# A change to a kernel

A Trainium2 kernel in raw Bass. Each change is traced through the code before it is run; then its result is given, and at the end why.

## The inputs

From the reference program:

~~~python
kernel_name = 'mk_flamingo_gated_d2_seqx_r4_02cdb5'
~~~

The reference program's inputs, by name, type and shape:

~~~text
x: float32 [16, 256, 256]
ctx_1024: float32 [16, 256, 256]
mask_B_ik0: int32 [16]
g_xattn: float32 [2]
g_ffn: float32 [2]
L0_xattn_Wq: float32 [256, 256]
L0_xattn_Wk: float32 [256, 256]
L0_xattn_Wv: float32 [256, 256]
L0_xattn_bv: float32 [256]
L0_xattn_Wo: float32 [256, 256]
L0_xattn_bo: float32 [256]
L0_ffn_gate_w: float32 [8, 256]
L0_ffn_up_w: float32 [8, 256, 256]
L0_ffn_up_b: float32 [8, 256]
L0_ffn_down_w: float32 [8, 256, 256]
L0_ffn_down_b: float32 [8, 256]
L0_ffn_sh_up_w: float32 [256, 256]
L0_ffn_sh_up_b: float32 [256]
L0_ffn_sh_down_w: float32 [256, 256]
L0_ffn_sh_down_b: float32 [256]
L1_xattn_W_q: float32 [256, 256]
L1_xattn_W_k: float32 [256, 256]
L1_xattn_W_v: float32 [256, 256]
L1_xattn_W_o: float32 [256, 256]
L1_ffn_Wp: float32 [256, 256]
L1_ffn_sim_matrix: float32 [8, 256]
L1_ffn_temperature: float32 []
L1_ffn_W1: float32 [8, 256, 1024]
L1_ffn_b1: float32 [8, 1024]
L1_ffn_W2: float32 [8, 1024, 256]
L1_ffn_b2: float32 [8, 256]
~~~

## The kernel

This version passes the check below. Parts that the changes do not touch are left out, as marked.

~~~python
from contextlib import ExitStack, nullcontext
import concourse.bass as bass
from concourse import mybir
P = 128
F32 = mybir.dt.float32
F32R = mybir.dt.float32r
BF16 = mybir.dt.bfloat16
I32 = mybir.dt.int32
U32 = mybir.dt.uint32
ALU = mybir.AluOpType
ACT = mybir.ActivationFunctionType
AX_X = mybir.AxisListType.X
# ... lines 13 to 15 left out
class Step:
    def __init__(self, pair, off, count):
        self.pair, self.off, self.count = pair, off, count
    def at(self, d):
        return self.pair * 2 + (self.off + d)
# ... lines 21 to 29 left out
def pipeline(eng, step, count, first, last, head, tail, while_below=None):
    for i in range(first, first + head):
        step(Step(0, i, count))
    lo, hi = first + head, last + 1 - tail
# ... lines 34 to 41 left out
def need(eng, sem, value, base=0):
    if isinstance(value, int) and value <= 0:
        return
    eng.wait_ge(sem, value + base)
def wait_apart(eng, sem, value, met, met_value):
    if not isinstance(value, int):
        value = eng.snap(value)
    eng.wait_ge(met, met_value)
    eng.wait_ge(sem, value)
class Resident:
    def __init__(self, nc, ctx, tokens, width):
        def sb(name, shape, dt):
            return ctx.enter_context(nc.sbuf_tensor(name, shape, dt))
        self.x = sb("x_rows", [P, tokens // P, width], F32)
        self.ident = sb("ident", [P, P], F32)
        self.ident16 = sb("ident16", [P, P], BF16)
        self.rows_sent = [[ctx.enter_context(nc.semaphore(f"rows_sent{layer}{n}")) for n in range(2)] for layer in range(2)]
        self.pads_sent = [ctx.enter_context(nc.semaphore(f"pads_sent{layer}")) for layer in range(2)]
        self.y_sent = [[ctx.enter_context(nc.semaphore(f"y_sent{layer}{n}")) for n in range(2)] for layer in range(2)]
        self.tanh_gates = sb("tanh_gates", [P, 4], F32)
        self.pad_rows = sb("pad_rows", [P, TT, ROW], F32)
def clear_semaphores(nc, ctx_sems):
    with nc.Block() as block:
        @block.gpsimd
        def _(pool):
            first = 0
            nums = sorted(s.num for s in ctx_sems)
            for n in range(len(nums)):
                if n + 1 == len(nums) or nums[n + 1] != nums[n] + 1:
                    pool.sem_clear(range(nums[first], nums[n] + 1))
                    first = n + 1
def setup_phase(nc, keep, g_xattn, g_ffn):
    with ExitStack() as ctx:
# ... lines 75 to 79 left out
        def _(sp):
            for n, g in enumerate((g_xattn, g_ffn)):
                row = g.rearrange("(a n) -> a n", a=1)
                sp.dma_start(gates[:, 2 * n:2 * n + 2], row.to_broadcast((P, 2))).then_inc(gates_loaded, 16)
# ... lines 84 to 87 left out
        @block.gpsimd
        def _(pool):
            nc.gpsimd.memset(keep.ident[:], 0.0).then_inc(idents_cleared, 1)
            nc.gpsimd.memset(keep.ident16[:], 0.0).then_inc(idents_cleared, 1)
            pool.wait_ge(idents_cleared, 2)
            for ident in (keep.ident, keep.ident16):
                nc.gpsimd.affine_select(out=ident[:], in_=ident[:], compare_op=ALU.not_equal, fill=1.0,
# ... lines 95 to 107 stand in the diff
    def spare(self, KC, FC):
        def view(tile, c):
            return tile[:].rearrange("p h s -> p (h s)").bitcast(F32R).rearrange("p (c f) -> p c f", c=c)
        return [view(t, KC) for t in self.q], [view(t, FC) for t in self.k]
    def load_w(self, eng, weights):
        for n, w in enumerate(weights):
            eng.dma_start(self.w_rows[:, n], w.rearrange("(c p) d -> p c d", p=P)).then_inc(self.w_loaded, 16)
# ... lines 115 to 125 left out
class Routed:
    def __init__(self, nc, ctx, layer, tokens, D, F):
        tag = f"t{layer}_"
        def sb(name, shape, dt=F32):
            return ctx.enter_context(nc.sbuf_tensor(tag + name, shape, dt))
        tiles = tile_count(tokens) + 2
        self.used_tiles = sb("used_tiles", [P, 1], I32)
        self.tile_expert = sb("tile_expert", [P, 1 + tiles], I32)
        self.tile_group = sb("tile_group", [P, 2 + tiles], I32)
        self.tile_row = sb("tile_row", [P, tiles], I32)
        self.up_bias = sb("up_bias", [P, EXPERTS * F // P])
        self.pad_slot = sb("pad_slot", [P, EXPERTS, TT], U32)
class FirstExpert:
    def __init__(self, nc, ctx, layer, D, F):
        self.up = ctx.enter_context(nc.sbuf_tensor(f"t{layer}_up0", [P, D // P, F], F32))
        self.down = ctx.enter_context(nc.sbuf_tensor(f"t{layer}_down0", [P, F // P, D], F32))
        self.w_loaded = ctx.enter_context(nc.semaphore(f"t{layer}_w_loaded0"))
# ... lines 143 to 145 left out
class ExpertWeights:
    def __init__(self, nc, ctx, layer, D, F, ahead=None):
        tag = f"t{layer}_"
        def sb(name, shape, dt=F32):
            return ctx.enter_context(nc.sbuf_tensor(tag + name, shape, dt))
        def sem(name):
            s = ctx.enter_context(nc.semaphore(tag + name))
            self.all_sems.append(s)
            return s
        self.all_sems = []
        self.ahead = ahead
        if ahead is None:
            self.up = [sb(f"up{n}", [P, D // P, F]) for n in range(2)]
            self.down = [sb(f"down{n}", [P, F // P, D]) for n in range(2)]
            self.w_loaded = [sem(f"w_loaded{n}") for n in range(2)]
        else:
            self.up = [ahead.up, sb("up1", [P, D // P, F])]
            self.down = [ahead.down, sb("down1", [P, F // P, D])]
            self.w_loaded = [ahead.w_loaded, sem("w_loaded1")]
        self.down_bias = sb("down_bias", [P, EXPERTS, D])
        self.bias_loaded = sem("bias_loaded")
# ... lines 167 to 169 left out
    def load_first(self, eng, up_w, down_w, down_b):
# ... lines 171 to 173 left out
        eng.dma_start(self.down_bias[:], row.to_broadcast((P,) + tuple(down_b.shape))).then_inc(self.bias_loaded, 16)
def layer_phase(nc, keep, routed, stacks, layer, x_in, ctx_in, lens, weights, biases, F, up_b, gate, shared, load_experts, xs, x_acc):
    B, S, D = ctx_in.shape
    H, HD = 16, D // 16
    KC, TC = D // P, S // P
    causal = soft = layer == 0
    scale = HD ** -0.5
    PAIRS = ((0, 0), (1, 0), (2, 0), (0, 1), (1, 1), (0, 2))
    STACK = HD * len(PAIRS)
    MASK_ROWS = 0 if causal else 2
    MAX_ROW = STACK + MASK_ROWS
    HH = H // 2
    MP = 2
    VW = 2 * HD
# ... lines 188 to 194 stand in the diff
    tokens = B * S
    R = region_rows(tokens)
    E = EXPERTS
    FC = F // P
    tiles = tile_count(tokens) + 2
    GW = E if soft else D + E
    J = tokens // TS
    all_sems = []
    with ExitStack() as ctx:
        def sb(name, shape, dt=F32):
            return ctx.enter_context(nc.sbuf_tensor(f"a{layer}_" + name, shape, dt))
        def pair(name, shape, dt=F32):
            return [sb(f"{name}{n}", shape, dt) for n in range(2)]
        def rsb(name, shape, dt=F32):
            return ctx.enter_context(nc.sbuf_tensor(f"r{layer}_" + name, shape, dt))
        def sem(name):
            s = ctx.enter_context(nc.semaphore(f"a{layer}_" + name))
            all_sems.append(s)
            return s
        def sems(name):
            return [sem(f"{name}{n}") for n in range(2)]
        def rsem(name):
            s = ctx.enter_context(nc.semaphore(f"r{layer}_" + name))
            all_sems.append(s)
            return s
# ... lines 220 to 226 stand in the diff
        ctx_t = [pair(f"ctx_t{n}_", [P, KC, S], F32R) for n in range(2)]
        stats = sb("stats", [P, TC, 6])
        mean_var = sb("mean_var", [P, TC, 2])
        var_eps = sb("var_eps", [P, TC])
        eps = sb("eps", [P, TC])
        minus_half = sb("minus_half", [P, TC])
        rstd = sb("rstd", [P, TC])
        qk = sb("qk", [P, 2 * KC, S])
        rest = sb("rest", [P, 2 * KC, S])
        parts = pair("parts", [P, 2 * KC, 3, S], BF16)
        row_max = sb("row_max", [P, TC, H])
        max_parts = sb("max_parts", [P, TC, 2, MP, HH], BF16)
        max_t = [pair(f"max_t{half}_", [MP * HH, S], BF16) for half in range(2)]
# ... lines 240 to 246 stand in the diff
            mask_ts = sb("mask_ts", [P, 2, P], BF16)
            bv_rows = sb("bv_rows", [P, KC, GH, 2, HD])
            bv_cols = sb("bv_cols", [P, KC, P])
            bo_rows = sb("bo_rows", [P, D])
        else:
            lens_i = sb("lens_i", [P, B], I32)
            lens_f = sb("lens_f", [P, B])
# ... lines 254 to 333 left out
        scores = [ctx.enter_context(nc.psum_tensor(f"a{layer}_scores{n}", [P, 512], F32)) for n in range(2)]
        scores_t = [ctx.enter_context(nc.psum_tensor(f"a{layer}_scores_t{n}", [P, 512], F32)) for n in range(2)]
        pv = [ctx.enter_context(nc.psum_tensor(f"a{layer}_pv{n}", [P, 512], F32)) for n in range(2)]
# ... lines 337 to 344 left out
        consts_ready = sem("consts_ready")
# ... lines 346 to 380 left out
        scores_done = sem("scores_done")
        maxed = sem("maxed")
        max_hi = sem("max_hi")
        max_ready = sem("max_ready")
        max_turned = sem("max_turned")
        max_t_ready = sem("max_t_ready")
        max_stacked = [sems(f"max_stacked_half{half}_") for half in range(2)]
# ... lines 388 to 394 stand in the diff
        r_loaded = rsem("loaded")
        r_consts_step = rsem("consts_step")
        r_consts_ready = rsem("consts_ready")
        prep_turned = rsem("prep_turned")
        prep_copied = rsem("prep_copied")
        sim_step = rsem("sim_step")
        prep_done = rsem("prep_done")
# ... lines 402 to 434 left out
            sh_up_done = rsem("sh_up_done")
            sh_bent = rsem("sh_bent")
            sh_hidden_ready = rsem("sh_hidden_ready")
            sh_down_done = rsem("sh_down_done")
            sh_added = rsem("sh_added")
        x_tiles = x_in.rearrange("b (c p) d -> b p c d", p=P)
        ctx_tiles = ctx_in.rearrange("b (c p) d -> b p c d", p=P)
        acc_tiles = x_acc[0:tokens, :].rearrange("(b c p) d -> b p c d", c=TC, p=P)
        N_CONSTS = 2 if causal else 1
        N_READY = 8 if causal else 1
        N_LOADS = 6 if soft else 4
        SHARES = 5 if soft else 2
        STACK_DMAS = 2 * len(PAIRS) + (0 if causal else 1)
        GATE_AT, O_AT, V_AT, RANK_AT, CTX_AT = (1 if soft else 2, 4, 6, 9, 12)
        FIRST, LAST, HEAD, TAIL = -3, B + 1, B + 5, 0
        def w_view(w, n):
            return w[:, n].rearrange("p c (o d h) -> p (c o) d h", o=KC, d=HD) if n < 2 else w[:, n].rearrange("p c d -> p (c d)")
        def stage_view(n):
            return stage[n % 2][:].rearrange("p (c h d) -> p c d h", c=KC * KC, d=HD) if n < 2 else stage[n % 2][:]
# ... lines 454 to 458 left out
        def _(sp):
            if causal:
                stacks.load_w(sp, weights)
# ... lines 462 to 464 left out
            if not causal:
                for n in range(2):
                    ones = stacks.ones_row[:].unsqueeze(1).to_broadcast((2, H, S))
                    sp.dma_start(q_stack[n][STACK:STACK + 2, :, :], ones).then_inc(q_ones_set, 16)
            if causal:
                bv, bo = biases
                sp.dma_start(ctx_rows[1][:, 0], bv.rearrange("(a d) -> a d", a=1).to_broadcast((P, D))).then_inc(consts_loaded, 16)
                sp.dma_start(bo_rows[:], bo.rearrange("(a d) -> a d", a=1).to_broadcast((P, D))).then_inc(consts_loaded, 16)
            else:
                sp.dma_start(lens_i[:], lens.rearrange("(a n) -> a n", a=1).to_broadcast((P, B))).then_inc(consts_loaded, 16)
            sp.dma_start(up_b_rows[:], up_b.rearrange("e (c p) -> (e c) p", p=P)).then_inc(r_loaded, 16)
            if soft:
# ... lines 477 to 481 left out
                sp.dma_start(sh_down_bias[:], sh_down_b.rearrange("(a d) -> a d", a=1).to_broadcast((P, D))).then_inc(r_loaded, 16)
            else:
# ... lines 484 to 486 left out
                sp.dma_start(temp[:], temperature.rearrange("(a d) -> a d", a=1).to_broadcast((P, 1))).then_inc(r_loaded, 16)
            sp.wait_ge(consts_ready, N_READY)
            if causal:
# ... lines 490 to 494 left out
            def step(i):
# ... lines 496 to 501 left out
                if i.has(2):
                    p = i.par(2)
                    need(sp, parts_ready, i.at(2) + 1)
                    for half in range(2):
                        need(sp, scores_t_done, i.at(0) * H + HH * (half + 1))
                        hs = slice(half * HH, half * HH + HH)
                        at = 0
                        for q, k in PAIRS:
                            sp.dma_start(q_stack[p][at:at + HD, hs, :], parts[p][:, half, q, :]).then_inc(stacked[half][p], 16)
                            sp.dma_start(k_stack[p][at:at + HD, hs, :], parts[p][:, KC + half, k, :]).then_inc(stacked[half][p], 16)
                            at += HD
                        if not causal:
                            need(sp, mask_done, i.at(2) + 1)
                            row = mask_row[p][STACK:STACK + 2, :].unsqueeze(1).to_broadcast((2, HH, S))
                            sp.dma_start(k_stack[p][STACK:STACK + 2, hs, :], row).then_inc(stacked[half][p], 16)
# ... lines 517 to 527 left out
        def _(pool):
            if causal:
                for n in range(2):
                    nc.gpsimd.memset(q_stack[n][STACK:P, :, :], 1.0).then_inc(ones_filled, 1)
                nc.gpsimd.memset(stacks.ones_row[:], 1.0).then_inc(ones_filled, 1)
# ... lines 533 to 535 left out
            if causal:
# ... lines 537 to 555 left out
            nc.gpsimd.memset(var_eps[:], 1.0).then_inc(consts_ready, 1)
            def rstd_of(b):
# ... lines 558 to 561 left out
                if causal:
# ... lines 563 to 565 left out
                    nc.gpsimd.tensor_tensor(x_rows(b), x_rows(b), bo_rows[:].unsqueeze(1).to_broadcast((P, TC, D)), ALU.add).then_inc(x_biased, 1)
            rstd_of(0)
            if causal:
# ... lines 569 to 584 left out
            if causal:
                nc.gpsimd.iota(pad_rows[:, :, D + 1], pattern=[[P, TT]], base=tokens, channel_multiplier=1,
                               allow_small_or_imprecise_dtypes=True).then_inc(r_consts_step, 1)
            pool.wait_ge(r_consts_step, 5 if causal else 4)
            nc.gpsimd.memset(r_rstd[:], 1.0).then_inc(r_consts_ready, 1)
            if not causal:
# ... lines 591 to 606 left out
            def bias_x(i):
# ... lines 608 to 611 left out
                nc.gpsimd.tensor_tensor(x_rows(b), x_rows(b), sh_down_bias[:].unsqueeze(1).to_broadcast((P, TC, D)), ALU.add).then_inc(sh_x_biased, 1)
# ... lines 613 to 617 left out
            def mark_mask(p):
                nc.gpsimd.tensor_scalar(mask_row[p][:], iota_t[:], len_now[:, 0:1], neg_col[:, 0:1], ALU.is_ge, ALU.mult).then_inc(mask_done, 1)
            def send_rows(i):
                b, p = i.at(-2), i.par(-2)
                wait_apart(pool, rows_ready, b + 1, consts_ready, 1)
# ... lines 623 to 627 left out
            def step(i):
# ... lines 629 to 632 left out
                if not causal and i.has(3):
# ... lines 634 to 636 left out
                if not causal and i.has(3):
# ... lines 638 to 643 left out
                if not causal and i.has(3):
# ... lines 645 to 650 left out
                    rstd_of(i.at(4))
                if i.has(-2):
                    send_rows(i)
            pipeline(pool, step, B, FIRST, LAST, HEAD, TAIL)
            for n in range(2):
                pool.wait_ge(rows_sent[n], 16 * 2 * TC * B // 2)
        @block.vector
# ... lines 658 to 667 stand in the diff
                for m in range(KC):
                    src = ctx_rows[1][:, 0, m * P:(m + 1) * P].rearrange("p (half n d) -> p half n d", half=2, d=HD)
                    for half in range(2):
                        last = nc.vector.tensor_copy(bv_rows[:, m, :, half, :], src[:, half])
                last.then_inc(bv_spread, 1)
            else:
                nc.vector.tensor_copy(lens_f[:], lens_i[:]).then_inc(bo_gated, 1)
# ... lines 675 to 684 left out
            def ln_apply(b, p):
                dve.wait_ge(rstd_done, b + 1)
                need(dve, xn_turned, b - 1)
                for c in range(TC):
                    last = nc.vector.tensor_scalar(xn[p][:, c, :], keep.x[:, b * TC + c, :], mean_var[:, c, 0:1],
                                                   rstd[:, c:c + 1], ALU.subtract, ALU.mult)
                last.then_inc(xn_ready, 1)
            dve.wait_ge(w_loaded, 64 * (layer + 1))
            for c in range(KC):
                for m in range(KC):
                    src = w_rows[:, 3, c, m * P:(m + 1) * P].rearrange("p (half n d) -> p half n d", half=2, d=HD)
# ... lines 696 to 705 left out
            if causal:
# ... lines 707 to 709 left out
                nc.vector.tensor_scalar(bo_rows[:], bo_rows[:], keep.tanh_gates[:, gate_col:gate_col + 1], None, ALU.mult).then_inc(bo_gated, 1)
            dve.wait_ge(r_consts_ready, 1)
            dve.wait_ge(r_loaded, 16 * N_LOADS)
            if soft:
                nc.vector.tensor_scalar(sh_down[:], sh_down[:], 0.5, None, ALU.mult)
                nc.vector.tensor_scalar(sh_down_bias[:], sh_down_bias[:], keep.tanh_gates[:, ffn_gate_col:ffn_gate_col + 1], None,
                                        ALU.mult).then_inc(prep_done, 1)
            else:
                dve.wait_ge(sim_step, 3)
                nc.vector.tensor_scalar(sim_unit[:], sim_rows[:], sim_rnorm[:, 0:1], None, ALU.mult).then_inc(sim_step, 1)
                nc.vector.reciprocal(temp_recip[:], temp[:]).then_inc(prep_done, 1)
                dve.wait_ge(prep_done, 1)
            def evac_k(i):
                b, p = i.at(2), i.par(2)
                need(dve, part_rest, b)
                dve.wait_ge(valid_done, b + 1)
# ... lines 726 to 741 stand in the diff
                if causal:
                    dve.wait_ge(x_biased, b + 1)
                at = x_rows(b).rearrange("p c d -> p (c d)")
                nc.vector.scalar_tensor_tensor(out=at, in0=stage[1][:], scalar=keep.tanh_gates[:, gate_col:gate_col + 1],
                                               in1=at, op0=ALU.mult, op1=ALU.add).then_inc(x_updated, 1)
            def evac_v(i):
# ... lines 748 to 754 stand in the diff
                dve.wait_ge(hi_done, i.at(3) + 1)
                nc.vector.tensor_tensor(lo, bank[:], hi.bitcast(F32), ALU.subtract).then_inc(ready, 1)
            def row_maxima(i, h):
                dve.wait_ge(scores_done, i.at(1) * H + h + 1)
                bank = scores[h % 2]
                if causal:
                    need(dve, maxed, i.at(1) * H + h - 1)
                    for c, cols in ((0, slice(0, P)), (1, slice(P, 3 * P))):
                        last = nc.vector.tensor_tensor_reduce(masked[h % 2][:, cols], bank[:, cols], mask_st[:].rearrange("p n t -> p (n t)")[:, cols],
                                                              1.0, -3e38, ALU.add, ALU.max, row_max[:, c, h:h + 1])
                    last.then_inc(maxed, 1)
                else:
                    nc.vector.reduce_max(row_max[:, :, h], bank[:].rearrange("p (c t) -> p c t", c=TC), AX_X).then_inc(maxed, 1)
            def split_max(i, half):
                b = i.at(1)
                n = 2 * b + half + 1
                hs = slice(half * HH, half * HH + HH)
                dve.wait_ge(maxed, b * H + HH * (half + 1))
                need(dve, max_turned, n - 2)
                nc.vector.tensor_scalar(max_parts[:, :, half, 0, :], row_max[:, :, hs], -1.0, None, ALU.mult).then_inc(max_hi, 1)
                dve.wait_ge(max_hi, n)
                nc.vector.scalar_tensor_tensor(out=max_parts[:, :, half, 1, :], in0=row_max[:, :, hs], scalar=-1.0,
                                               in1=max_parts[:, :, half, 0, :], op0=ALU.mult, op1=ALU.subtract).then_inc(max_ready, 1)
            def route_stats(i):
                b = i.at(-1)
                wait_apart(dve, x_updated, b + 1, consts_ready, 1)
# ... lines 781 to 783 left out
            def route_mean(i):
                wait_apart(dve, r_stats_done, i.at(-1) + 1, consts_ready, 1)
# ... lines 786 to 788 left out
            def route_apply(i):
# ... lines 790 to 792 left out
                for c in range(TC):
                    last = nc.vector.tensor_scalar(rows[p][:, 0, c, 0:D], keep.x[:, b * TC + c, :], r_mean_var[:, c, 0:1],
                                                   r_rstd[:, c:c + 1], ALU.subtract, ALU.mult)
# ... lines 796 to 799 left out
            def scale_scores(i):
                dve.wait_ge(gate_copied, i.at(-2) + 1)
                dve.wait_ge(rnorm_done, i.at(-2) + 1)
                for c in range(TC):
                    last = nc.vector.tensor_scalar(gate_scores[:, c, :], raw_scores[:, c, :], proj_rnorm[:, c:c + 1], temp_recip[:, 0:1], ALU.mult, ALU.mult)
                last.then_inc(scores_ready, 1)
            def pick_top(i):
                wait_apart(dve, gate_copied if soft else scores_ready, i.at(-2) + 1, consts_ready, 1)
# ... lines 808 to 810 left out
            def pick_index(i):
                b = i.at(-2)
                wait_apart(dve, top_done, b + 1, consts_ready, 1)
# ... lines 814 to 816 left out
                nc.vector.tensor_tensor(below_top[:], top[:], top[:, :, 0:1].to_broadcast((P, TC, E)), ALU.subtract).then_inc(below_done, 1)
# ... lines 818 to 820 left out
            def mark_chosen(i):
                b = i.at(-2)
                dve.wait_ge(index_f_done, b + 1)
                nc.vector.tensor_tensor(one_hot[:].rearrange("p k c e -> p (k c) e"),
                                        expert_iota[:].unsqueeze(1).to_broadcast((P, 2 * TC, E)),
                                        top_index_f[:].rearrange("p k c -> p (k c)").unsqueeze(2).to_broadcast((P, 2 * TC, E)),
# ... lines 827 to 829 left out
            def sum_shares(i):
# ... lines 831 to 833 left out
                if soft:
                    nc.vector.reduce_sum(exp_sum[:], exps[:], AX_X).then_inc(share_step, 1)
                    dve.wait_ge(share_step, steps + 1)
                    nc.vector.reciprocal(exp_recip[:], exp_sum[:]).then_inc(share_step, 1)
                    dve.wait_ge(share_step, steps + 2)
                    nc.vector.tensor_tensor(share[:], exps[:, :, 0:2], exp_recip[:].unsqueeze(2).to_broadcast((P, TC, 2)), ALU.mult).then_inc(share_step, 1)
                else:
                    nc.vector.tensor_tensor(share_sum[:], exps[:, :, 0], exps[:, :, 1], ALU.add).then_inc(share_step, 1)
            def weigh_rows(i):
# ... lines 843 to 849 left out
                nc.vector.reciprocal(share_recip[:], share_sum[:]).then_inc(share_step, 1)
                dve.wait_ge(share_step, steps + SHARES)
                halves = share if soft else exps
                nc.vector.scalar_tensor_tensor(out=rows[p][:, :, :, D].rearrange("p k c -> p c k"), in0=halves[:, :, 0:2],
                                               scalar=keep.tanh_gates[:, ffn_gate_col:ffn_gate_col + 1],
                                               in1=share_recip[:].unsqueeze(2).to_broadcast((P, TC, 2)), op0=ALU.mult, op1=ALU.mult)
                nc.vector.tensor_copy(rows[p][:, :, :, D + 1], token_ids[:, bass.ds(b * TC, TC)].unsqueeze(1).to_broadcast((P, 2, TC))).then_inc(rows_ready, 1)
            def place_rows(i):
# ... lines 858 to 860 left out
                nc.vector.tensor_tensor(place[:], stage[1][:, 0:TC * E].rearrange("p (c e) -> p c e", c=TC),
                                        next_row[:].unsqueeze(1).to_broadcast((P, TC, E)), ALU.add).then_inc(placed, 1)
                dve.wait_ge(placed, b + 1)
                nc.vector.tensor_tensor(next_row[:], next_row[:], stage[1][:, TC * E:TC * E + E], ALU.add).then_inc(counted, 1)
                nc.vector.tensor_tensor(place_of[:].rearrange("p k c e -> p k (c e)"), one_hot[:].rearrange("p k c e -> p k (c e)"),
                                        place[:].rearrange("p c e -> p (c e)").unsqueeze(1).to_broadcast((P, 2, TC * E)), ALU.mult).then_inc(place_picked, 1)
# ... lines 867 to 872 left out
            def bend_hidden(i):
# ... lines 874 to 876 left out
                nc.vector.scalar_tensor_tensor(out=flat[0], in0=flat[1], scalar=1.0, in1=flat[0],
                                               op0=ALU.add, op1=ALU.mult).then_inc(sh_hidden_ready, 1)
            def add_shared(i):
                b = i.at(-2)
                dve.wait_ge(sh_down_done, b + 1)
                dve.wait_ge(sh_x_biased, b + 1)
                at = x_rows(b).rearrange("p c d -> p (c d)")
                nc.vector.scalar_tensor_tensor(out=at, in0=stage[1][:], scalar=keep.tanh_gates[:, ffn_gate_col:ffn_gate_col + 1],
# ... lines 885 to 893 stand in the diff
                    if h == 12 and i.has(4):
                        dve.wait_ge(stats_done, i.at(4) + 1)
                    if i.has(1):
                        row_maxima(i, h)
                    if h == GATE_AT + 1 and not soft and i.has(-2):
                        floor_ss(i)
                    if h == GATE_AT + 2 and i.has(-2):
# ... lines 901 to 913 left out
                    if not causal and h == V_AT + 1 and i.has(1):
# ... lines 915 to 930 left out
                        sum_slots(i)
                    if h == CTX_AT + 1 and i.has(3):
                        turned_lo(i, ctx_t, stage[1], ctx_hi_done, ctx_t_ready)
                    if h == 12 and i.has(4):
                        ln_mean(i.at(4))
                    if h == 12 and soft and i.has(-2):
                        bend_hidden(i)
# ... lines 938 to 949 stand in the diff
                    add_shared(i)
            pipeline(dve, step, B, FIRST, LAST, HEAD, TAIL)
            steps = [0]
            def tail_step(ins):
                steps[0] += 1
                ins.then_inc(table_step, 1)
                dve.wait_ge(table_step, steps[0])
            dve.wait_ge(counted, B)
            tail_step(nc.vector.tensor_tensor(pad_slot_f[:], next_row[:].unsqueeze(2).to_broadcast((P, E, TT)),
                                              pad_offset[:].unsqueeze(1).to_broadcast((P, E, TT)), ALU.add))
            nc.vector.tensor_copy(pad_slot[:], pad_slot_f[:])
            tail_step(nc.vector.tensor_tensor(count[:], next_row[:], region_start[:], ALU.subtract))
            tail_step(nc.vector.tensor_tensor(beyond[:], count[:].unsqueeze(2).to_broadcast((P, E, J)),
                                              full_steps[:].unsqueeze(1).to_broadcast((P, E, J)), ALU.is_gt))
# ... lines 964 to 968 left out
            tail_step(nc.vector.tensor_tensor(past[:], tile_iota[:].unsqueeze(2).to_broadcast((P, tiles, E)),
                                              ends[:].unsqueeze(1).to_broadcast((P, tiles, E)), ALU.is_ge))
            tail_step(nc.vector.reduce_sum(region[:], past[:], AX_X))
            tail_step(nc.vector.tensor_tensor(past_tiles[:], past[:], n_tiles[:].unsqueeze(1).to_broadcast((P, tiles, E)), ALU.mult))
            tail_step(nc.vector.reduce_sum(first_tile[:], past_tiles[:], AX_X))
            tail_step(nc.vector.tensor_tensor(in_region[:], tile_iota[:], first_tile[:], ALU.subtract))
            tail_step(nc.vector.tensor_scalar(row_f[:], region[:], float(R), None, ALU.mult))
            tail_step(nc.vector.scalar_tensor_tensor(out=row_f[:], in0=in_region[:], scalar=float(TS), in1=row_f[:], op0=ALU.mult, op1=ALU.add))
            nc.vector.tensor_copy(routed.tile_row[:], row_f[:])
            tail_step(nc.vector.tensor_tensor(group_f[:], past[:, :, E - 1], in_region[:], ALU.mult))
# ... lines 979 to 986 left out
        def _(act):
# ... lines 988 to 995 left out
            if causal:
# ... lines 997 to 1017 left out
                nc.scalar.activation(qk[:, 0:KC, :].rearrange("p c s -> p (c s)"), stage[0][:], ACT.Copy, scale=scale).then_inc(q_ready, 1)
            def evac_k(i):
                b = i.at(2)
                act.wait_ge(k_done, b + 1)
                nc.scalar.activation(qk[:, KC:2 * KC, :].rearrange("p c s -> p (c s)"), stage[0][:], ACT.Copy).then_inc(k_ready, 1)
            def evac_v(i):
# ... lines 1024 to 1030 stand in the diff
                act.wait_ge(q_ready, b + 1)
                act.wait_ge(k_ready, b + 1)
                for half in range(2):
                    need(act, stacked[half][p], i.half(2) * 16 * STACK_DMAS)
                nc.scalar.activation(parts[p][:, :, 0, :], qk[:], ACT.Copy).then_inc(part_hi, 1)
            def cut_mid(i):
                act.wait_ge(part_rest, i.at(2) + 1)
                nc.scalar.activation(parts[i.par(2)][:, :, 1, :], rest[:], ACT.Copy).then_inc(part_mid, 1)
            def stack_max(i, d, half):
# ... lines 1040 to 1045 left out
                act.dma_start(q_stack[p][MAX_ROW:MAX_ROW + MP, half * HH:half * HH + HH, :], turned[:]).then_inc(max_stacked[half][p], 16)
# ... lines 1047 to 1056 left out
            def exponentials(i, h):
                b = i.at(0)
                width = 3 * P if causal else 4 * P
                act.wait_ge(scores_t_done, b * H + h + 1)
                if h % GH == 0:
                    need(act, pv_done, b * GROUPS + h // GH - 1)
                nc.scalar.activation(probs[h % NP][:, 0:width], scores_t[h % 2][:, 0:width], ACT.Exp).then_inc(probs_ready, 1)
# ... lines 1064 to 1100 left out
            def step(i):
# ... lines 1102 to 1105 left out
                if causal and i.has(2):
                    evac_k(i)
                for h in range(H):
                    if i.has(0):
                        exponentials(i, h)
                    if causal and h == V_AT + 1 and i.has(1):
# ... lines 1112 to 1134 left out
        def _(pe):
# ... lines 1136 to 1152 left out
            pe.wait_ge(consts_ready, N_READY)
            if causal:
# ... lines 1155 to 1191 left out
            if not causal:
                pe.wait_ge(q_ones_set, 32)
            def turn(bank, src, done):
                for kc in range(KC):
                    for c in range(TC):
                        last = nc.tensor.transpose(bank[:, kc * S + c * P:kc * S + c * P + P], src(c, kc), keep.ident[:])
                last.then_inc(done, 1)
            TERMS = ((0, 0), (0, 1), (1, 0))
            def project_t(bank, n, cols, done):
                for m in range(KC):
                    for kc in range(KC):
                        for w, x in TERMS:
                            last = nc.tensor.matmul(bank[:, m * S:(m + 1) * S], w_t[w][:, n, kc, m * P:(m + 1) * P], cols[x][:, kc, :],
                                                    start=(kc == 0 and (w, x) == TERMS[0]), stop=(kc == KC - 1 and (w, x) == TERMS[-1]))
                last.then_inc(done, 1)
            def project(bank, n, cols, done):
                for c in range(TC):
                    for kc in range(KC):
                        for w, x in TERMS:
                            last = nc.tensor.matmul(bank[:, c * D:(c + 1) * D], cols[x][:, kc, c * P:(c + 1) * P], w_t[w][:, n, kc, :],
                                                    start=(kc == 0 and (w, x) == TERMS[0]), stop=(kc == KC - 1 and (w, x) == TERMS[-1]))
                last.then_inc(done, 1)
            def turn_max(i, d, half):
                wait_apart(pe, max_ready, 2 * i.at(d) + half + 1, consts_ready, N_READY)
# ... lines 1216 to 1260 left out
            def project_heads(i):
                need(pe, max_t_ready, 2 * i.upto(0))
                need(pe, gate_copied, i.upto(-2))
                pe.wait_ge(heads_t_ready, i.at(-1) * 2 + 2)
                for c in range(TC):
                    for m in range(KC):
                        last = nc.tensor.matmul(stage[1][:, c * D:(c + 1) * D], heads_t[i.par(-1)][:, m, c * P:(c + 1) * P], wo_t[:, m, :],
# ... lines 1268 to 1274 left out
            def rank(i):
# ... lines 1276 to 1278 left out
                wait_apart(pe, chosen_ready, b + 1, consts_ready, N_READY)
# ... lines 1280 to 1319 left out
            def score_head(i, h):
# ... lines 1321 to 1323 left out
                need(pe, maxed, b * H + h - 1)
                bank, q, k = scores[h % 2], q_stack[p], k_stack[p]
                at = slice(0, STACK + MASK_ROWS)
                if causal:
                    nc.tensor.matmul(bank[:, 0:P], q[at, h, 0:P], k[at, h, 0:P], start=True, stop=True)
                    last = nc.tensor.matmul(bank[:, P:3 * P], q[at, h, P:S], k[at, h, :], start=True, stop=True)
                else:
                    for c in range(TC):
                        last = nc.tensor.matmul(bank[:, c * S:(c + 1) * S], q[at, h, c * P:(c + 1) * P], k[at, h, :], start=True, stop=True)
                last.then_inc(scores_done, 1)
            def score_head_t(i, h):
# ... lines 1335 to 1337 left out
                need(pe, probs_ready, b * H + h - 1)
                bank, q, k = scores_t[h % 2], q_stack[p], k_stack[p]
                at = slice(0, MAX_ROW + MP)
                if causal:
                    nc.tensor.matmul(bank[:, 0:P], keep.ident16[:], mask_ts[:, 0, :], start=True, stop=False)
                    nc.tensor.matmul(bank[:, 0:P], k[at, h, 0:P], q[at, h, 0:P], start=False, stop=True)
                    nc.tensor.matmul(bank[:, P:2 * P], k[at, h, 0:P], q[at, h, P:S], start=True, stop=True)
                    nc.tensor.matmul(bank[:, 2 * P:3 * P], keep.ident16[:], mask_ts[:, 1, :], start=True, stop=False)
                    last = nc.tensor.matmul(bank[:, 2 * P:3 * P], k[at, h, P:S], q[at, h, P:S], start=False, stop=True)
                else:
                    for c in range(TC):
                        last = nc.tensor.matmul(bank[:, c * S:(c + 1) * S], k[at, h, c * P:(c + 1) * P], q[at, h, :], start=True, stop=True)
                last.then_inc(scores_t_done, 1)
            def mix_group(i, d, g):
                b, p = i.at(d), i.par(d)
                pe.wait_ge(probs_ready, b * H + (g + 1) * GH)
# ... lines 1354 to 1372 stand in the diff
                    project_q(i)
                if i.has(-1):
                    mix_group(i, -1, GROUPS - 1)
                if i.has(0):
                    turn_max_late(i)
                if i.has(2):
                    project_k(i)
                for h in range(H):
                    if i.has(1):
                        score_head(i, h)
                    if i.has(0):
                        score_head_t(i, h)
                        if h % GH == 1 and h > GH:
                            mix_group(i, 0, h // GH - 1)
# ... lines 1387 to 1408 left out
def expert_phase(nc, keep, routed, held, layer, F, act_func, up_w, down_w, down_b, xs, x_acc, load_ahead=None, ahead=None, stacks=None):
    D = keep.x.shape[2]
    tokens = keep.x.shape[1] * P
    E = EXPERTS
    KC, FC = D // P, F // P
# ... lines 1414 to 1419 left out
    with ExitStack() as ctx:
        def sb(name, shape, dt=F32):
            return ctx.enter_context(nc.sbuf_tensor(tag + name, shape, dt))
        def sem(name):
            s = ctx.enter_context(nc.semaphore(tag + name))
            all_sems.append(s)
            return s
        own = held if held is not None else ExpertWeights(nc, ctx, layer, D, F, ahead)
        up, down, down_bias = own.up, own.down, own.down_bias
# ... lines 1429 to 1431 left out
        if split:
            xs_hi, xs_lo = ([sb(f"xs_{part}{n}", [P, KC, TS], F32R) for n in range(2)] for part in ("hi", "lo"))
            hidden_hi, hidden_lo = (sb(f"hidden_{part}", [P, FC, TS], F32R) for part in ("hi", "lo"))
            up_hi = [sb(f"up_hi{n}", [P, KC, F], F32R) for n in range(2)]
            down_hi = [sb(f"down_hi{n}", [P, FC, D], F32R) for n in range(2)]
            up_lo, down_lo = stacks.spare(KC, FC)
# ... lines 1438 to 1441 left out
        def bank(name):
            return ctx.enter_context(nc.psum_tensor(tag + name, [P, 512], F32))
        turned = bank("turned")
        h_bank = [bank(f"h{n}") for n in range(N_BANKS)]
        y_bank = bank("y_bank")
        bias_loaded, w_loaded = own.bias_loaded, own.w_loaded
# ... lines 1448 to 1494 left out
        def _(sp):
# ... lines 1496 to 1507 left out
            if held is None:
                own.load_first(sp, up_w, down_w, down_b)
            def step(i):
                t = i.at(0)
                if not (isinstance(t, int) and t == 0):
                    def load(e, n):
                        sp.wait_ge(y_done, t)
                        own.load_weights(sp, up_w, down_w, e, n)
# ... lines 1516 to 1549 left out
        def _(dve):
# ... lines 1551 to 1572 left out
            def step(i):
# ... lines 1574 to 1584 left out
                nc.vector.tensor_tensor(y_biased[p][:], y_bank[:].rearrange("p (c d) -> p c d", c=TT),
                                        down_bias[:, bass.ds(e, 1), :].to_broadcast((P, TT, D)), ALU.add).then_inc(bias_added, 1)
                dve.wait_ge(bias_added, t + 1)
                dve.wait_ge(meta_ready, t + 1)
                for c in range(TT):
                    last = nc.vector.tensor_scalar(y[p][:, c, :], y_biased[p][:, c, :], weight[p][:, c:c + 1], None, ALU.mult)
# ... lines 1591 to 1666 left out
    clear_semaphores(nc, all_sems + own.all_sems)
def gated_flamingo(nc, p, out):
    x, ctx_in, lens = p["x"], p["ctx_1024"], p["mask_B_ik0"]
    B, S, D = x.shape
    tokens = B * S
    F0 = p["L0_ffn_up_w"].shape[2]
    F1 = p["L1_ffn_W1"].shape[2]
# ... lines 1674 to 1687 stand in the diff
            held = ExpertWeights(nc, tables, 0, D, F0)
            layer_phase(nc, keep, routed, stacks, 0, x, ctx_in, None, [p[f"L0_xattn_{w}"] for w in ("Wq", "Wk", "Wv", "Wo")],
                        [p["L0_xattn_bv"], p["L0_xattn_bo"]], F0, up_b, [p["L0_ffn_gate_w"]],
                        [p[f"L0_ffn_sh_{w}"] for w in ("up_w", "up_b", "down_w", "down_b")],
                        lambda sp: held.load_first(sp, up_w, down_w, down_b), xs, x_mid)
            expert_phase(nc, keep, routed, held, 0, F0, ACT.Silu, up_w, down_w, down_b, xs, x_mid,
                         lambda sp: stacks.load_w(sp, [p[f"L1_xattn_{w}"] for w in ("W_q", "W_k", "W_v", "W_o")]))
        up_w, up_b, down_w, down_b = (p[f"L1_ffn_{w}"] for w in ("W1", "b1", "W2", "b2"))
        first = FirstExpert(nc, layers, 1, D, F1)
        layer_phase(nc, keep, routed1, stacks, 1, x_mid[0:tokens, :].rearrange("(b s) d -> b s d", s=S), ctx_in, lens,
                    None, None, F1, up_b,
                    [p["L1_ffn_Wp"], p["L1_ffn_sim_matrix"], p["L1_ffn_temperature"]], None,
                    lambda sp: first.load(sp, up_w, down_w), xs, out)
        expert_phase(nc, keep, routed1, None, 1, F1, ACT.Gelu, up_w, down_w, down_b, xs, out, None, first, stacks)
# ... lines 1702 to 1717 left out
    B, S, D = inputs["x"].shape
# ... lines 1719 to 1722 left out
~~~

## The check

Each version is built for the chip and then run in the instruction-level simulator with its race detector on. The run must end, and the outputs must be finite and agree with the reference within bounds. A version can fail by a data race, a semaphore race, a deadlock, NaN or inf, wrong values, a read of memory that it has not written, or a refusal by the build. The simulator fills memory that was never written with NaN and refuses most reads of bytes that still belong to an earlier tile.

## Change 1, to the kernel above

~~~diff
--- before.py
+++ after.py
@@ -95,13 +95,12 @@
                                         base=0, pattern=[[-1, P]], channel_multiplier=1)
     clear_semaphores(nc, [gates_loaded, idents_cleared])
 class Stacks:
-    def __init__(self, nc, ctx, S, D, H, HD, PAD, pad_cols):
+    def __init__(self, nc, ctx, S, D, H, v_cols):
         def sb(name, shape, dt=F32):
             return ctx.enter_context(nc.sbuf_tensor("s_" + name, shape, dt))
         self.q = [sb(f"q_stack{n}", [P, H, S], BF16) for n in range(2)]
         self.k = [sb(f"k_stack{n}", [P, H, S], BF16) for n in range(2)]
-        self.v_pad = [sb(f"v_pad{n}", [P, pad_cols]) for n in range(2)]
-        self.ones_pad = sb("ones_pad", [P, PAD + HD + PAD])
+        self.v_ones = [sb(f"v_ones{n}", [P, v_cols]) for n in range(2)]
         self.ones_row = sb("ones_row", [2, S], BF16)
         self.w_rows = sb("w_rows", [P, 4, D // P, D])
         self.w_loaded = ctx.enter_context(nc.semaphore("s_w_loaded"))
@@ -188,7 +187,7 @@
     GH = P // VW
     GROUPS = H // GH
     NP = 2 * GH
-    PAD = VW - HD
+    QB = S // VW
     gate_col = layer
     ffn_gate_col = 2 + layer
     NT = B * TC
@@ -220,7 +219,7 @@
         w_t = [sb(f"w_{part}", [P, 3, KC, D], F32R) for part in ("hi", "lo")]
         assert HH * HD == P
         w_rows, w_loaded = stacks.w_rows, stacks.w_loaded
-        q_stack, k_stack, v_pad, ones_pad = stacks.q, stacks.k, stacks.v_pad, stacks.ones_pad
+        q_stack, k_stack, v_ones = stacks.q, stacks.k, stacks.v_ones
         ctx_rows = pair("ctx_rows", [P, TC, D])
         xn = pair("xn", [P, TC, D])
         xn_t = [pair(f"xn_t{n}_", [P, KC, S], F32R) for n in range(2)]
@@ -240,7 +239,8 @@
         probs = [sb(f"probs{n}", [P, 512]) for n in range(NP - 4)] + [w_rows[:, n].rearrange("p c d -> p (c d)") for n in range(4)]
         wo_rows = probs[0][:].rearrange("p (o m n half d) -> p o m n half d", o=KC, m=KC, n=GH, half=2)
         wo_t = sb("wo_t", [P, KC, D])
-        den_recip = sb("den_recip", [P, KC, S])
+        pv_rows = sb("pv_rows", [P, 2, QB, VW])
+        den_recip = sb("den_recip", [P, 2, QB])
         heads_t = pair("heads_t", [P, KC, S])
         if causal:
             mask_st = sb("mask_st", [P, 3, P], BF16)
@@ -388,7 +388,9 @@
         scores_t_done = sem("scores_t_done")
         probs_ready = sem("probs_ready")
         pv_done = sem("pv_done")
+        heads_turned = sem("heads_turned")
         recip_done = sem("recip_done")
+        heads_scaled = sem("heads_scaled")
         heads_t_ready = sem("heads_t_ready")
         o_done = sem("o_done")
         x_updated = sem("x_updated")
@@ -658,10 +660,8 @@
         def _(dve):
             if causal:
                 for n in range(2):
-                    nc.vector.memset(v_pad[n][:], 0.0).then_inc(consts_ready, 1)
+                    nc.vector.memset(v_ones[n][:], 1.0).then_inc(consts_ready, 1)
                     nc.vector.memset(k_stack[n][STACK:P, :, :], 1.0).then_inc(consts_ready, 1)
-                for at, value in ((0, 0.0), (PAD, 1.0), (PAD + HD, 0.0)):
-                    nc.vector.memset(ones_pad[:, at:at + HD], value).then_inc(consts_ready, 1)
             dve.wait_ge(consts_ready, N_READY)
             dve.wait_ge(consts_loaded, 16 * N_CONSTS)
             if causal:
@@ -726,16 +726,25 @@
                 dve.wait_ge(k_done, b + 1)
                 nc.vector.tensor_tensor(qk[:, KC:2 * KC, :], stage[0][:].rearrange("p (c s) -> p c s", c=KC),
                                         valid[:].unsqueeze(1).to_broadcast((P, KC, S)), ALU.mult).then_inc(k_ready, 1)
-            def invert_dens(i, d, m, part):
+            def turn_heads(i, d, m):
                 b = i.at(d)
-                cols = slice(part * P, part * P + P)
+                need(dve, heads_t_ready, 2 * b + m)
                 dve.wait_ge(pv_done, b * GROUPS + (m + 1) * 2)
-                nc.vector.reciprocal(den_recip[:, m, cols], pv[m][:, S + part * P:S + part * P + P]).then_inc(recip_done, 1)
-            def divide(i, d, m):
+                nc.vector.transpose(pv_rows[:].rearrange("p g b w -> p (g b w)"), pv[m][:]).then_inc(heads_turned, 1)
+            def scale_heads(i, d, m):
+                b = i.at(d)
+                done = 2 * b + m + 1
+                dve.wait_ge(heads_turned, done)
+                nc.vector.reciprocal(den_recip[:], pv_rows[:, :, :, HD]).then_inc(recip_done, 1)
+                dve.wait_ge(recip_done, done)
+                rows_of = pv_rows[:, :, :, 0:HD]
+                nc.vector.tensor_tensor(rows_of, rows_of, den_recip[:].unsqueeze(3).to_broadcast((P, 2, QB, HD)), ALU.mult).then_inc(heads_scaled, 1)
+            def turn_back(i, d, m):
                 b, p = i.at(d), i.par(d)
                 need(dve, o_done, b - 1)
-                dve.wait_ge(recip_done, (b * KC + m + 1) * TC)
-                nc.vector.tensor_tensor(heads_t[p][:, m, :], pv[m][:, 0:S], den_recip[:, m, :], ALU.mult).then_inc(heads_t_ready, 1)
+                dve.wait_ge(heads_scaled, 2 * b + m + 1)
+                nc.vector.transpose(heads_t[p][:, m, :].rearrange("p (b g w) -> p b g w", b=QB, g=2),
+                                    pv_rows[:, :, :, 0:HD].rearrange("p g b w -> p b g w")).then_inc(heads_t_ready, 1)
             def update_x(i):
                 b = i.at(-1)
                 dve.wait_ge(o_done, b + 1)
@@ -748,7 +757,7 @@
                 b, p = i.at(1), i.par(1)
                 dve.wait_ge(v_done, b + 1)
                 need(dve, pv_done, (b - 1) * GROUPS)
-                nc.vector.tensor_copy(v_pad[p][:, PAD:].rearrange("p (n w) -> p n w", w=VW)[:, :, 0:HD],
+                nc.vector.tensor_copy(v_ones[p][:].rearrange("p (n w) -> p n w", w=VW)[:, :, 0:HD],
                                       stage[1][:].rearrange("p (n w) -> p n w", w=HD)).then_inc(v_ready, 1)
             def turned_lo(i, out, bank, hi_done, ready):
                 hi, lo = (x[:].rearrange("p c s -> p (c s)") for x in out[i.par(3)])
@@ -885,9 +894,9 @@
                                                in1=at, op0=ALU.mult, op1=ALU.add).then_inc(sh_added, 1)
             def step(i):
                 if i.has(-1):
-                    invert_dens(i, -1, 1, 0)
-                    invert_dens(i, -1, 1, 1)
-                    divide(i, -1, 1)
+                    turn_heads(i, -1, 1)
+                    scale_heads(i, -1, 1)
+                    turn_back(i, -1, 1)
                 if not causal and i.has(2):
                     evac_k(i)
                 for h in range(H):
@@ -938,12 +947,12 @@
                     if h == 13 and i.has(-2):
                         weigh_rows(i)
                     if h == 14 and i.has(0):
-                        invert_dens(i, 0, 0, 0)
+                        turn_heads(i, 0, 0)
                     if h == 14 and i.has(4):
                         ln_apply(i.at(4), i.par(4))
                     if h == 15 and i.has(0):
-                        invert_dens(i, 0, 0, 1)
-                        divide(i, 0, 0)
+                        scale_heads(i, 0, 0)
+                        turn_back(i, 0, 0)
                 if i.has(1):
                     split_max(i, 1)
                 if soft and i.has(-2):
@@ -1024,7 +1033,7 @@
                 b, p = i.at(1), i.par(1)
                 act.wait_ge(v_done, b + 1)
                 need(act, pv_done, (b - 1) * GROUPS)
-                nc.scalar.activation(v_pad[p][:, PAD:].rearrange("p (n w) -> p n w", w=VW)[:, :, 0:HD],
+                nc.scalar.activation(v_ones[p][:].rearrange("p (n w) -> p n w", w=VW)[:, :, 0:HD],
                                      stage[1][:].rearrange("p (n w) -> p n w", w=HD), ACT.Copy).then_inc(v_ready, 1)
             def cut_hi(i):
                 b, p = i.at(2), i.par(2)
@@ -1354,19 +1363,16 @@
                 if g == 0:
                     pe.wait_ge(v_ready, b + 1)
                 if g % 2 == 0:
-                    need(pe, heads_t_ready, (b - 1) * 2 + g // 2 + 1)
+                    need(pe, heads_turned, (b - 1) * 2 + g // 2 + 1)
                 bank, half = pv[g // 2], g % 2
-                own = PAD * (1 - half)
-                for what in range(2):
-                    for t in range(TC):
-                        first, col = (t * P, t * S) if causal else (0, t * S)
-                        for n in range(GH):
-                            h = g * GH + n
-                            at = own + (t * H + h) * VW
-                            cols = v_pad[p][:, at:at + VW] if what == 0 else ones_pad[:, own:own + VW]
-                            last = nc.tensor.matmul(bank[n * VW:(n + 1) * VW, what * S + first:what * S + S], cols,
-                                                    probs[h % NP][:, col:col + S - first], start=(half == 0 and what == 0 and t == 0),
-                                                    stop=(half == 1 and what == 1 and t == TC - 1), tile_position=(0, n * VW))
+                for t in range(TC):
+                    first, col = (t * P, t * S) if causal else (0, t * S)
+                    for n in range(GH):
+                        h = g * GH + n
+                        at = (t * H + h) * VW
+                        last = nc.tensor.matmul(bank[n * VW:(n + 1) * VW, half * S + first:half * S + S], v_ones[p][:, at:at + VW],
+                                                probs[h % NP][:, col:col + S - first], start=(half == 0 and t == 0),
+                                                stop=(half == 1 and t == TC - 1), tile_position=(0, n * VW))
                 last.then_inc(pv_done, 1)
             def step(i):
                 if i.has(2):
@@ -1674,14 +1680,13 @@
     xs = nc.dram_tensor("routed_rows_dram", (routed_rows(tokens), ROW), F32, kind="Internal").ap()
     x_mid = nc.dram_tensor("x_mid_dram", (tokens + TS, D), F32, kind="Internal").ap()
     H, HD = 16, D // 16
-    PAD = HD
-    pad_cols = PAD + S // P * H * 2 * HD
+    v_cols = S // P * H * 2 * HD
     with ExitStack() as ctx:
         keep = Resident(nc, ctx, tokens, D)
         setup_phase(nc, keep, p["g_xattn"], p["g_ffn"])
         routed1 = Routed(nc, ctx, 1, tokens, D, F1)
         layers = ctx.enter_context(ExitStack())
-        stacks = Stacks(nc, layers, S, D, H, HD, PAD, pad_cols)
+        stacks = Stacks(nc, layers, S, D, H, v_cols)
         with ExitStack() as tables:
             up_w, up_b, down_w, down_b = (p[f"L0_ffn_{w}"] for w in ("up_w", "up_b", "down_w", "down_b"))
             routed = Routed(nc, tables, 0, tokens, D, F0)
~~~

### Trace

1. Hunks in order.
   - `Stacks`: drops `v_pad` and `ones_pad`, adds `v_ones` of `[P, v_cols]`.
   - Constants: `PAD` goes, `QB = S // VW` comes.
   - `layer_phase` unpacks `v_ones`.
   - Buffers: `pv_rows [P, 2, QB, VW]` added, `den_recip` shrinks to `[P, 2, QB]`.
   - Semaphores: `heads_turned` and `heads_scaled` added.
   - Vector prologue: two `v_ones` memsets to 1.0 replace two `v_pad` memsets, and the loop of three `ones_pad` memsets goes.
   - `invert_dens`/`divide` become `turn_heads`/`scale_heads`/`turn_back`, on `pv[m]`, `pv_rows`, `den_recip` and `heads_t`.
   - Vector and scalar `evac_v`: the destination becomes `v_ones`.
   - Vector `step`: call sites at the head and at h = 14, 15.
   - `mix_group`: one matmul sweep per half, with `half * S` columns, and the wait moves to `heads_turned`.
   - `gated_flamingo`: `v_cols` is passed in.

2. Numbers. `VW = 2 * HD`, `GH = P // VW`, and HH * HD is asserted to be P with HH = 8, so HD = 16, D = 256, VW = 32, GH = 4, GROUPS = 4. A bank of 512 fp32 split as `[p (c s)]` with c = KC = 2 gives S = 256, so TC = 2 and QB = 8. `v_cols` = 2 * 16 * 32 = 1024. The largest matmul offset is (1 * 16 + 15) * 32 = 992, ending at 1024, which is in bounds.

3. Space. Per partition the change is -128 bytes for the two pads, -192 for `ones_pad`, -1984 for `den_recip` and +2048 for `pv_rows`, or -256 in all. No growth needs a total.

4. Vector prologue. The removed lines include `nc.vector.memset(ones_pad[:, at:at + HD], value).then_inc(consts_ready, 1)`, run for three values of `at`. Which waits counted on them? Before, in the causal layer: two `v_pad` memsets, two `k_stack` memsets and three `ones_pad` memsets make 7. The pool's `nc.gpsimd.memset(var_eps[:], 1.0).then_inc(consts_ready, 1)` makes 8. This agrees with `N_READY = 8 if causal else 1`. For the non-causal layer only the pool's increment remains, and the constant there is 1, so the same accounting fits both arms.

5. After: two `v_ones` memsets and two `k_stack` memsets make 4, and the pool's one makes 5. Does any hunk alter `N_READY`? That line stands among the printed lines after `acc_tiles`, between the semaphore hunk and the vector prologue hunk, and no hunk covers it. It stays 8. Does any hunk add a `consts_ready` increment elsewhere? None: the new increments go to `heads_turned`, `recip_done`, `heads_scaled` and `heads_t_ready`.

6. Follow the first causal trip, layer 0. The vector queue issues four memsets and then reaches `dve.wait_ge(consts_ready, N_READY)`, needing 8. The value stops at 5. The sync queue reaches `sp.wait_ge(consts_ready, N_READY)` and stops, and the tensor queue has `pe.wait_ge(consts_ready, N_READY)`. The pool may go on to its own later waits, but its one printed increment has been spent.
   Could hidden lines supply three more? Some lines of the pool and scalar blocks are left out, so this cannot be read directly. If hidden lines raised `consts_ready` further, the old total would exceed 8, and a wait for 8 would not have covered every constant. The match 7 + 1 = 8, and 1 for the other layer, leaves no room for them. The Trainium skill's page on debugging hangs names an unsatisfiable semaphore wait as a usual cause of a hang, and this is one.

7. Remaining places: `mix_group`. `start=(half == 0 and t == 0)` is issued for n = 0..3, each at partitions 32n. The skill's PSUM page says a starting matmul clears the written bits of the whole bank over the quadrants it writes. Each n lies in its own quadrant, so no group clears another's bits. Half 1's first matmul has no start, but its columns 256:512 were cleared by half 0, so it overwrites. Causal t = 1 adds onto columns 128:256 of its half, already written by t = 0. The accumulation is sound.

8. `turn_heads`. A 32x32 block transpose takes `pv[m]` at partition 32n + j, column half * 256 + 32b + q, to `pv_rows` partition 32n + q, index [half, b, j]. Since the `v_ones` columns 16:32 of each head keep 1.0, j = HD holds the denominator, which is what `scale_heads` inverts. The source is fp32 PSUM as the only tensor input and the destination is SBUF, which the PSUM page allows by engine.

9. `turn_back`. The input view is `p b g w` with (g, w) spanning 32 columns per block. The output lands at partition 32n + 16 * half + w, column 32b + q. The old `own = PAD * (1 - half)` put half 0 in rows 0:16 and half 1 in rows 16:32 of each 32, so `wo_t` still matches. Whether the builder accepts the 4-D pattern, the Trainium skill does not say; nothing printed shows a refusal.

10. New waits. `turn_heads` for b = 0, m = 0 needs nothing, and m = 1 needs `heads_t_ready` 1, already given by `turn_back` of m = 0 at h = 15. For a middle b = 3, m = 0, it needs 6, given by m = 1 of b = 2 at the head of that step. The read of `pv_rows` is thus finished before its overwrite. `scale_heads` waits on `heads_turned`, then on `recip_done`; `turn_back` waits on `heads_scaled`. Every same-engine read after write has a semaphore.

11. Tensor reuse. `need(pe, heads_turned, (b - 1) * 2 + g // 2 + 1)` for b = 1, g = 0 asks for 1, raised by b = 0, m = 0. For g = 2 it asks for 2, raised by m = 1 at the head of the next vector step. The bank's only reader is now the first transpose, so waiting for it is enough. No cycle arises there.

12. `evac_v` waits `need(..., pv_done, (b - 1) * GROUPS)`, so the group two batches back has finished with that `v_ones` slot. The ones columns are never rewritten, and layer 1 inherits them through `stacks`. The memsets precede the scalar engine's write in layer 0 through `consts_ready`, which is the count already found short.

13. Weighing. The new arithmetic, layout and loop waits hold as printed. The prologue does not: three increments left with `ones_pad` while every full-count wait still asks for 8 and the printed total is 5. This is met on every schedule, at the start of layer 0, before any attention work. The residual doubt is an unseen increment of `consts_ready`, or an earlier refusal of a transpose pattern. The forecast is a deadlock on `consts_ready`.

Verdict before the run: it deadlocks (chance of passing: 4 in 100).

### Result

The version deadlocked.

~~~text
DeadlockException: Deadlock detected!
simulate(): machine quiescent with 22 timeline(s) still parked — deadlock:
  core 0 I-1193: parked on SemWait { wait: SyncWait { sync_type: semaphore, id: 124, ant_name: Some("a0_consts_ready"), wait_mode: sem_ge_imm, wait_value: Some(8), wait_reg: None }, receive_overhead_ns: 11 }
  core 0 I-119: parked on SemWait { wait: SyncWait { sync_type: semaphore, id: 124, ant_name: Some("a0_consts_ready"), wait_mode: sem_ge_imm, wait_value: Some(8), wait_reg: None }, receive_overhead_ns: 0 }
  core 0 I-3923: parked on SemWait { wait: SyncWait { sync_type: semaphore, id: 116, ant_name: Some("a0_w_turned"), wait_mode: sem_ge_imm, wait_value: Some(3), wait_reg: None }, receive_overhead_ns: 8 }
  core 0 I-5285: parked on SemWait { wait: SyncWait { sync_type: semaphore, id: 118, ant_name: Some("a0_w_ready"), wait_mode: sem_ge_imm, wait_value: Some(1), wait_reg: None }, receive_overhead_ns: 29 }
[cut]
~~~

## Trying a fix

Steps 4 to 6 found this fault. The message's `a0_consts_ready` waits, parked at 8, need `N_READY`, but the remaining producers total 5: four vector memsets and one pool memset. The constant must become 5; the printed waits take it by name. The list is cut after the `a0_w_turned` and `a0_w_ready` waits.

~~~diff
--- before.py
+++ after.py
@@ -444,5 +444,5 @@
         acc_tiles = x_acc[0:tokens, :].rearrange("(b c p) d -> b p c d", c=TC, p=P)
         N_CONSTS = 2 if causal else 1
-        N_READY = 8 if causal else 1
+        N_READY = 5 if causal else 1
         N_LOADS = 6 if soft else 4
         SHARES = 5 if soft else 2
~~~

A wait for 5 passes only after both `v_ones` memsets, both `k_stack` memsets and the pool's `var_eps` memset, so every constant stays covered and no space is added. The non-causal arm keeps 1. The risks are an unseen literal 8, an unseen increment, or a fault in the new transposes that the stall hid; their views, bounds and waits read sound, so a pass is likely. Chance of passing: 88 in 100.

The patched version passed the check.

The pass confirms that five increments open the full-count waits and that the new transposes run; the patched version was not run on a chip. It cures the fault: all remaining initialisers stay awaited, and nothing is given up. The cause's "the printed waits take it by name" is too wide: `wait_apart(pool, rows_ready, b + 1, consts_ready, 1)`, like several vector waits, takes a literal 1, which remains reachable.

## Why change 1 failed

The rule, from the code: `dve.wait_ge(consts_ready, N_READY)` opens only when the increments issued to `consts_ready` reach `N_READY`. Before the change, the three increments of the `ones_pad` memsets helped to make that count reachable.

A chip would hang too: nothing printed raises the value further. Not run on hardware.

The trace in hindsight. The forecast was right, by the right cause. Steps 4 to 6 decided it, and they hold.

Step 6 argued about left-out pool and scalar lines from the match with 8 and 1. The deadlock at 8 and the pass at 5 settle that no hidden increments made up the three. Step 9 left open whether the builder accepts the 4-D transpose pattern; the patched version, which keeps it, passed the build and the check, so the doubt in step 13 about an earlier refusal falls. The failing run stopped before any attention work, so only the patched version's pass exercises the new transposes and waits.

To carry over. When a change removes initialisers that each raise a shared readiness semaphore, recount the remaining increments against the constant that the full-count waits use, separately for each layer's branch.
